# A change to a kernel

A Trainium2 kernel in raw Bass. Each change is traced through the code before it is run; then its result is given, and at the end why.

## The inputs

From the reference program:

~~~python
kernel_name = 'mk_adaln_d1_jaxref_r8_c0fe92'
~~~

The reference program's inputs, by name, type and shape:

~~~text
L0_attn_hidden_states: float32 [1, 2048, 512]
L0_attn_W_in: float32 [2048, 512]
L0_attn_conv_w: float32 [1024, 4]
L0_attn_conv_b: float32 [1024]
L0_attn_Wx: float32 [64, 1024]
L0_attn_dt_ln_w: float32 [32]
L0_attn_b_ln_w: float32 [16]
L0_attn_c_ln_w: float32 [16]
L0_attn_Wdt: float32 [1024, 32]
L0_attn_dt_bias: float32 [1024]
L0_attn_A: float32 [1024, 16]
L0_attn_D_param: float32 [1024]
L0_attn_W_out: float32 [512, 1024]
L0_ffn_W: float32 [512, 512]
L0_ffn_b: float32 [512]
L0_ffn_A: float32 [512, 32]
L0_ffn_Bmat: float32 [32, 512]
L0_ffn_LiMEs: float32 [8, 32]
L0_c: float32 [1, 512]
L0_wmod: float32 [512, 3072]
~~~

## The kernel

This version passes the check below. Parts that the changes do not touch are left out, as marked.

~~~python
import concourse.bass as bass
from concourse import mybir
from contextlib import ExitStack
L, H, D, NS, R, K = 2048, 512, 1024, 16, 32, 4
E, RANK = 8, 32
P = 128
T = 256
NC = L // T
TT = T // P
DB = D // P
KT = H // P
HB = DB // 2
PAIRS = DB // 2
ITEMS = 2 * NS
BANKS = 2 * ITEMS
USES = 8
GROUP = 2
SLOT_LOADS = NS // GROUP // 2
XP = R + 2 * NS
class Chunk:
    def __init__(self, k, turn, par):
        self.k, self.turn, self.par = k, turn, par
        self.links = {}
    def first(self):
        return isinstance(self.k, int) and self.k == 0
    def later(self, n):
        return not isinstance(self.k, int) or self.k >= n
def static(k):
    return Chunk(k, k // 2, k % 2)
def build(nc, x, w_in, conv_w, conv_b, w_x, dt_w, b_w, c_w, w_dt, dt_bias, a_neg, d_par, w_out,
          ffn_w, ffn_b, ffn_a, bmat, limes, limes_t, cond, wmod, out):
    f32 = mybir.dt.float32
    ALU = mybir.AluOpType
    ACT = mybir.ActivationFunctionType
    AX = mybir.AxisListType.X
    with ExitStack() as ctx:
        def sb(name, *shape):
            return ctx.enter_context(nc.sbuf_tensor(name, list(shape), f32))
        def bank(name):
            return ctx.enter_context(nc.psum_tensor(name, [P, 512], f32))
        def sem(name):
            return ctx.enter_context(nc.semaphore(name))
# ... lines 43 to 54 left out
        an = sb("an", P, NS, DB)
# ... lines 56 to 65 left out
        ident = sb("ident", P, P)
# ... lines 67 to 84 left out
        cn = [sb(f"cn{i}", P, TT, NS) for i in range(2)]
        dt_t = sb("dt_t", R, T)
        b_t = sb("b_t", NS, T)
        delta = [sb(f"delta{i}", P, DB, T) for i in range(2)]
        du = [sb(f"du{i}", P, DB, T) for i in range(2)]
        brow = [sb(f"brow{i}", P, GROUP, T) for i in range(2)]
        drive = [sb(f"drive{i}", P, HB, T) for i in range(2)]
        st = [sb(f"st{i}", P, HB, T) for i in range(2)]
        carry = sb("carry", P, NS, DB)
        acc = [sb(f"acc{i}", P, TT, D) for i in range(2)]
        y = sb("y", P, DB, T)
# ... lines 96 to 102 left out
        bmv = sb("bmv", P, TT, 2)
        brs = sb("brs", P, TT, 2)
        zk = sb("zk", RANK, T)
        zall = sb("zall", RANK, L)
        hs = sb("hs", P, L // P, E)
        ds = sb("ds", P, L // P, E)
        lt = L // P
        tw = [st[0][:, 0:1, :].rearrange("p a t -> p (a t)")[:, i * lt * E:(i + 1) * lt * E]
              .rearrange("p (a b) -> p a b", b=E) for i in range(2)]
        tw += [st[0][:, 1:3, :].rearrange("p a t -> p (a t)")[:, i * lt * E:(i + 1) * lt * E]
               .rearrange("p (a b) -> p a b", b=E) for i in range(3)]
        tmx = sb("tmx", P, 2)
        tmr = sb("tmr", P, 2)
        tm = sb("tm", P, 4, lt)
        b_dram = nc.dram_tensor("b_rows", [2, NS, T], f32, kind="Internal").ap()
        base_dram = nc.dram_tensor("base", [L, H], f32, kind="Internal").ap()
        decay = [bank(f"decay{i}") for i in range(2)]
        stt = [bank(f"stt{i}") for i in range(2)]
        fp = [bank(f"fp{i}") for i in range(2)]
        bp = [bank(f"bp{i}") for i in range(2)]
        def nothing(c, p):
            pass
        def two(b):
            return (b if isinstance(b, bass.AP) else b[:, :]).rearrange("p (a t) -> p a t", a=2)
        w_loaded = [sem(f"w_loaded{i}") for i in range(4)]
        mod_loaded = sem("mod_loaded")
        const_made = sem("const_made")
# ... lines 130 to 158 left out
        decay_ready = sem("decay_ready")
        scan_done = sem("scan_done")
        drive_ready = sem("drive_ready")
        carry_saved = sem("carry_saved")
        st_turned = sem("st_turned")
        y_added = sem("y_added")
        r_full = [sem(f"r_full{i}") for i in range(2)]
        r_used = [sem(f"r_used{i}") for i in range(2)]
# ... lines 167 to 174 left out
        r_vlink = sem("r_vlink")
        r_alink = sem("r_alink")
        base_out = sem("base_out")
        t_link = sem("t_link")
        t_act = sem("t_act")
        t_pe = sem("t_pe")
        t_red = sem("t_red")
        base_in = sem("base_in")
        out_done = sem("out_done")
        GATE_USES = PAIRS // 2
        def before(c, use):
            last = isinstance(c.k, int) and c.k == NC - 1
            return USES * c.k + GATE_USES + use + (GATE_USES if use >= 3 and not last else 0)
        def before_gates(c, use):
            return use if c.first() else USES * c.k - 3 + use
        Y, ATTN, NORM, LIN, ADAPT = 0, 2, 3, 4, 5
        LEAST = -41.0
        F_VLINKS, F_ALINKS, F_GLINKS = 31, 14, 4
        R_VLINKS, R_ALINKS, G_ALINKS = 5, 1, 2 * PAIRS
        class Links:
            def __init__(self, eng, s, per):
                self.eng, self.s, self.per = eng, s, per
            def __call__(self, c, ins, wait=True):
                n = c.links[self.s.name] = c.links.get(self.s.name, 0) + 1
                ins.then_inc(self.s, 1)
                if wait:
                    self.eng.wait_ge(self.s, self.per * c.k + n)
            def close(self, c):
                assert c.links[self.s.name] == self.per, (self.s.name, c.links[self.s.name])
# ... lines 204 to 207 left out
        TAIL_W, TAIL_WT = 19, 5
        wt_all = [ub[0:E, 2 * q:2 * q + 2, :].rearrange("p a b -> p (a b)") for q in range(4)]
        block = ctx.enter_context(nc.Block())
        def over_chunks(eng, front, scan, back, gates):
            c0 = static(0)
            for p in range(ITEMS):
                front(c0, p)
            def chunk(c, prev, nxt):
                for p in range(ITEMS):
                    scan(c, p)
                    if prev is not None:
                        back(prev, p)
                    if nxt is not None:
                        front(nxt, p)
                    gates(c, p)
            chunk(c0, None, static(1))
            chunk(static(1), static(0), static(2))
            with eng.Fori(0, NC // 2 - 2) as m:
                c = [Chunk(2 * m + 1, m, 1), Chunk(2 * m + 2, m + 1, 0), Chunk(2 * m + 3, m + 1, 1),
                     Chunk(2 * m + 4, m + 2, 0)]
                chunk(c[1], c[0], c[2])
                chunk(c[2], c[1], c[3])
            chunk(static(NC - 2), static(NC - 3), static(NC - 1))
            last = static(NC - 1)
            chunk(last, static(NC - 2), None)
            return last
        @block.sync
        def _(sp):
            def load(dst, src, s):
                sp.dma_start(dst, src).then_inc(s, 16)
            def value(e):
                return e if isinstance(e, int) else sp.snap(e)
# ... lines 240 to 273 left out
            def scan(c, p):
                if p == 0:
                    rows(c, 0)
                    rows(c, 1)
                elif p % (2 * GROUP) == 0 and p + 2 * GROUP < ITEMS:
                    rows(c, p // (2 * GROUP) + 1)
            def rows(c, g):
                if g == 0:
                    sp.wait_ge(b_out, 16 * c.k + 16)
                if g >= 2 or c.later(1):
                    sp.wait_ge(drive_ready, ITEMS * c.k + 2 * GROUP * (g - 1))
                load(brow[g % 2][:], b_dram[c.par, GROUP * g:GROUP * (g + 1), :][None].broadcast_to([P, GROUP, T]),
                     brow_in[g % 2])
            def back(c, p):
                if p == 0:
                    at = value(c.k * T)
                    if c.later(1):
                        sp.wait_ge(base_out, 16 * c.k)
                    else:
                        sp.wait_ge(folded, 3)
                    load(xr[:], x[0, bass.ds(at, T), :].rearrange("(t p) h -> p t h", p=P), xr_in)
                if p == 31:
                    at, done = value(c.k * T), value(before(c, LIN) + 1)
                    for s in r_used:
                        sp.wait_ge(s, done)
                    load(base_dram[bass.ds(at, T), :].rearrange("(t p) h -> p t h", p=P), xr[:], base_out)
            last = over_chunks(sp, front, scan, back, nothing)
            for p in range(ITEMS):
                back(last, p)
            sp.wait_ge(base_out, 16 * NC)
            sp.wait_ge(y_added, BANKS * NC)
            for q, b in enumerate(base_tiles):
                load(b, base_dram[q * 512:(q + 1) * 512, :].rearrange("(t p) h -> p t h", p=P), base_in)
            for q, b in enumerate(base_tiles):
                sp.wait_ge(out_ready, 4 * (q + 1))
                load(out[0, q * 512:(q + 1) * 512, :].rearrange("(t p) h -> p t h", p=P), b, out_done)
            sp.wait_ge(out_done, 16 * len(base_tiles))
        @block.tensor
        def _(pe):
            def mm(o, a, b, start=True, stop=True):
                return nc.tensor.matmul(o, a, b, start=start, stop=stop)
# ... lines 315 to 331 left out
            def free(c, b, u):
                if u or c.later(1):
                    pe.wait_ge(f_used[b], USES * c.k + u)
            def rfree(b, uses):
                if not isinstance(uses, int) or uses:
                    pe.wait_ge(r_used[b], uses)
            def front(c, p):
# ... lines 339 to 387 left out
                if 26 <= p < 26 + PAIRS:
                    i = p - 26
                    b = i % 2
                    if i == 0:
                        pe.wait_ge(f_used[1], USES * c.k + 6)
                    free(c, b, 6 + i // 2)
                    for j in range(2):
                        last = mm(two(fp[b])[:, j, :], wdt[:, (2 * i + j) * P:(2 * i + j + 1) * P], dt_t[:])
                    last.then_inc(f_full[b], 1)
            def scan(c, p):
                item, h = ITEMS * c.k + p, p % 2
                pe.wait_ge(scan_done, 2 * item + 2)
                for tt in range(TT):
                    if p or c.later(1):
                        pe.wait_ge(y_added, 2 * item + tt - 1)
                    for j in range(HB):
                        last = nc.tensor.transpose(stt[tt][:, j * P:(j + 1) * P],
                                                   st[h][:, j, tt * P:(tt + 1) * P], ident[:])
                    last.then_inc(st_turned, 1)
            def back(c, p):
                if p < PAIRS:
                    i = p
                    if i == 0:
                        pe.wait_ge(y_added, BANKS * c.k + BANKS)
                    rfree(i % 2, before(c, Y + i // 2))
                    for j in range(2):
                        for tt in range(TT):
                            last = nc.tensor.transpose(
                                two(bp[i % 2])[:, j, tt * P:(tt + 1) * P],
                                acc[c.par][:, tt, (2 * i + j) * P:(2 * i + j + 1) * P], ident[:])
                    last.then_inc(r_full[i % 2], 1)
                if 6 <= p < 14:
                    if p == 6:
                        rfree(0, before(c, ATTN))
                        rfree(1, before(c, ATTN))
                        if c.first():
                            pe.wait_ge(folded, 3)
                    tt, part = divmod(p - 6, 4)
                    for i in (2 * part, 2 * part + 1):
                        last = mm(bp[tt][:, :], y[:, i, tt * P:(tt + 1) * P], wout[:, i, :], i == 0, i == DB - 1)
                    if part == 3:
                        last.then_inc(r_full[tt], 1)
                if p == 23:
                    pe.wait_ge(r_xn, c.k + 1)
                    for b in range(2):
                        rfree(b, before(c, NORM))
                        for j in range(2):
                            for tt in range(TT):
                                last = nc.tensor.transpose(
                                    two(bp[b])[:, j, tt * P:(tt + 1) * P],
                                    x2[1 - c.par][:, tt, (2 * b + j) * P:(2 * b + j + 1) * P], ident[:])
                        last.then_inc(r_full[b], 1)
                if 25 <= p < 29:
                    if p == 25:
                        rfree(0, before(c, LIN))
                        rfree(1, before(c, LIN))
                    tt, part = divmod(p - 25, 2)
                    for q in (2 * part, 2 * part + 1):
                        mm(bp[tt][:, :], h2t[c.par][:, q, tt * P:(tt + 1) * P], fw[:, q, :], q == 0, False)
                    if part:
                        mm(bp[tt][:, :], ones[0:1, :], fb[:], False, True).then_inc(r_full[tt], 1)
                if p == 29:
                    rfree(0, before(c, ADAPT))
                    for tt in range(TT):
                        for q in range(KT):
                            mm(bp[0][:, tt * E:(tt + 1) * E], h2t[c.par][:, q, tt * P:(tt + 1) * P], fw8[:, q, :], q == 0, False)
                        mm(bp[0][:, tt * E:(tt + 1) * E], ones[0:1, :], fb8[:], False, True)
                    for q in range(KT):
                        last = mm(bp[0][0:RANK, T:2 * T], fa[:, q, :], h2t[c.par][:, q, :], q == 0, q == KT - 1)
                    last.then_inc(r_full[0], 1)
                if p == 31:
                    rfree(0, before(c, ADAPT) + 1)
                    rfree(1, before(c, ADAPT))
                    for tt in range(TT):
                        last = mm(bp[1][:, tt * E:(tt + 1) * E], zk[:, tt * P:(tt + 1) * P], limt[:])
                    last.then_inc(r_full[1], 1)
            def gates(c, p):
                if 14 <= p < 14 + DB:
                    i, j = divmod(p - 14, 2)
                    if c.first() and p == 14:
                        pe.wait_ge(w_loaded[2], 16)
                    if j == 0:
                        rfree(i % 2, before_gates(c, i // 2))
                    for q in range(KT):
                        last = mm(two(bp[i % 2])[:, j, :], win[:, q, D + (2 * i + j) * P:D + (2 * i + j + 1) * P],
                                  ht_in[c.par][:, q, :], q == 0, q == KT - 1)
                    if j:
                        last.then_inc(r_full[i % 2], 1)
            last_c = over_chunks(pe, front, scan, back, gates)
            for p in range(ITEMS):
                back(last_c, p)
            pe.wait_ge(t_link, TAIL_W)
            pe.wait_ge(f_used[0], USES * NC)
            pe.wait_ge(f_used[1], USES * NC)
            banks = [fp[0], fp[1], decay[0], decay[1]]
            for q in range(4):
                for i in range(4):
                    last = nc.tensor.transpose(banks[q][0:E, i * P:(i + 1) * P], tw[0][:, 4 * q + i, :], ident[:])
# ... lines 486 to 489 left out
            for q in range(4):
                pe.wait_ge(t_act, TAIL_WT + q + 1)
                mm(pbanks[q][0:RANK, :], lim[:], wt_all[q]).then_inc(t_pe, 1)
            for i in range(L // P):
# ... lines 494 to 499 left out
        def _(act):
            A = nc.scalar.activation
# ... lines 502 to 512 left out
            def front(c, p):
# ... lines 514 to 552 left out
                if p == 25:
# ... lines 554 to 557 left out
                    A(dt_t[:], fp[1][0:R, 0:T], ACT.Copy)
                    A(b_t[:], fp[1][0:NS, T:2 * T], ACT.Copy).then_inc(f_used[1], 1)
                if 27 <= p < 27 + PAIRS:
                    i = p - 27
                    b = i % 2
                    dl, e = delta[c.par], du[c.par]
                    act.wait_ge(f_full[b], USES * k + 7 + i // 2)
                    if c.later(2):
                        act.wait_ge(decay_ready, BANKS * (k - 1))
                        act.wait_ge(drive_ready, ITEMS * (k - 1))
                    for j in range(2):
                        m = 2 * i + j
                        A(e[:, m, :], two(fp[b])[:, j, :], ACT.Abs, bias=dtb[:, m:m + 1])
                        last = A(dl[:, m, :], two(fp[b])[:, j, :], ACT.Relu, bias=dtb[:, m:m + 1])
                    last.then_inc(f_used[b], 1)
                    act.wait_ge(f_used[b], USES * k + 7 + i // 2)
                    s = slice(2 * i, 2 * i + 2)
                    flink(c, A(e[:, s, :], e[:, s, :], ACT.Exp, scale=-1.0))
                    A(e[:, s, :], e[:, s, :], ACT.Ln, bias=1.0).then_inc(f_ln, 1)
                if p == ITEMS - 1:
                    flink.close(c)
            def scan(c, p):
                n, h = divmod(p, 2)
                if n == 0:
                    act.wait_ge(f_du, PAIRS * c.k + 2 * h + 2)
                for b in range(2):
                    if p or c.later(1):
                        act.wait_ge(scan_done, BANKS * c.k + 2 * p + b - 1)
                    for j in range(2):
                        m = HB * h + 2 * b + j
                        last = A(two(decay[b])[:, j, :], delta[c.par][:, m, :], ACT.Exp,
                                 scale=an[:, n, m:m + 1])
                    last.then_inc(decay_ready, 1)
            def back(c, p):
                k = c.k
                if p == 16:
                    act.wait_ge(r_var, k + 1)
                    rlink(c, A(brs[:, :, 0], bmv[:, :, 1], ACT.Ln))
                    A(brs[:, :, 0], brs[:, :, 0], ACT.Exp, scale=-0.5).then_inc(r_rstd, 1)
                if p == 24:
                    for b in range(2):
                        act.wait_ge(r_full[b], before(c, NORM) + 1)
                        for j in range(2):
                            q = 2 * b + j
                            last = A(h2t[c.par][:, q, :], two(bp[b])[:, j, :], ACT.Identity,
                                     scale=mcol[:, 3, q:q + 1], bias=mcol[:, 2, q:q + 1])
                        last.then_inc(r_used[b], 1)
                if p == 30:
                    act.wait_ge(r_full[0], before(c, ADAPT) + 1)
                    if c.later(1):
                        act.wait_ge(r_full[1], before(c, Y))
                    A(hs[:, bass.ds(TT * k, TT), :], bp[0][:, 0:TT * E].rearrange("p (a b) -> p a b", a=TT), ACT.Copy)
                    A(zall[:, bass.ds(T * k, T)], bp[0][0:RANK, T:2 * T], ACT.Copy)
                    A(zk[:], bp[0][0:RANK, T:2 * T], ACT.Copy).then_inc(r_used[0], 1)
                if p == 31:
                    act.wait_ge(r_full[1], before(c, ADAPT) + 1)
                    A(ds[:, bass.ds(TT * k, TT), :], bp[1][:, 0:TT * E].rearrange("p (a b) -> p a b", a=TT),
                      ACT.Copy).then_inc(r_used[1], 1)
                    rlink.close(c)
            def gates(c, p):
                k = c.k
                if p in (16, 18, 20, 22):
                    i = (p - 16) // 2
                    s = slice(2 * i, 2 * i + 2)
                    act.wait_ge(r_full[i % 2], before_gates(c, i // 2) + 1)
                    A(y[:, s, :], two(bp[i % 2]), ACT.Copy).then_inc(r_used[i % 2], 1)
                if p in (19, 21, 23, 25):
                    i = (p - 19) // 2
                    act.wait_ge(g_cut, PAIRS * k + i + 1)
                    glink(c, A(ge[i % 2][:], ge[i % 2][:], ACT.Exp, scale=-1.0))
                    glink(c, A(ge[i % 2][:], ge[i % 2][:], ACT.Ln, bias=1.0))
                    A(ge[i % 2][:], ge[i % 2][:], ACT.Exp, scale=-1.0).then_inc(g_s, 1)
                if p == ITEMS - 1:
                    glink.close(c)
# ... lines 632 to 635 left out
            act.wait_ge(r_used[1], USES * NC)
            A(tw[0][:], hs[:], ACT.Abs, scale=odd[:]).then_inc(t_act, 1)
            A(tw[1][:], ds[:], ACT.Abs, scale=odd[:]).then_inc(t_act, 1)
            act.wait_ge(t_link, 8)
            A(tw[2][:], tw[2][:], ACT.Exp).then_inc(t_act, 1)
            act.wait_ge(t_link, 13)
            A(tw[3][:], tw[3][:], ACT.Exp, scale=-2.0).then_inc(t_act, 1)
            act.wait_ge(t_act, 4)
            A(tw[3][:], tw[3][:], ACT.Identity, bias=1.0).then_inc(t_act, 1)
            banks = [fp[0], fp[1], decay[0], decay[1]]
            for q in range(4):
                act.wait_ge(t_pe, q + 1)
                A(wt_all[q], banks[q][0:E, :], ACT.Copy).then_inc(t_act, 1)
        @block.gpsimd
        def _(gp):
            G = nc.gpsimd
            G.memset(ident[:], 0.0).then_inc(setup_link, 1)
            G.memset(ones[:], 1.0).then_inc(const_made, 1)
            gp.wait_ge(setup_link, 1)
            G.affine_select(out=ident[:], in_=ident[:], compare_op=ALU.not_equal, fill=1.0, base=0,
                            pattern=[[-1, P]], channel_multiplier=1).then_inc(const_made, 1)
            G.memset(upre[:, :, 0:K - 1], 0.0)
            G.memset(carry[:], 0.0).then_inc(const_made, 1)
            gp.wait_ge(const_made, 3)
            gp.wait_ge(w_loaded[0], w_all[0])
            for i in range(DB):
                G.tensor_scalar(diag_d[:, i, :], ident[:], dp[:, i:i + 1], 1.0, ALU.mult, ALU.mult)
            G.tensor_scalar(wdt[:], wdt[:], dtw[:], 1.0, ALU.mult, ALU.mult).then_inc(folded, 1)
            glink = Links(gp, f_glink, F_GLINKS)
            def fold():
                gp.wait_ge(w_loaded[3], w_all[3])
                gp.wait_ge(mod_made, 3)
                G.tensor_copy(fw8[:], fw[:, :, 0:E])
                G.tensor_copy(fb8[:], fb[:, 0:E]).then_inc(folded, 1)
                gp.wait_ge(folded, 2)
                G.tensor_tensor(wout[:], wout[:], gbc[:, 0:1, :].broadcast_to([P, DB, H]), ALU.mult)
                G.tensor_tensor(fw[:], fw[:], gbc[:, 1:2, :].broadcast_to([P, KT, H]), ALU.mult)
                G.tensor_tensor(fb[:], fb[:], gbc[0:1, 1, :], ALU.mult)
                G.tensor_tensor(bm[:], bm[:], gbc[0:RANK, 1, :], ALU.mult).then_inc(folded, 1)
            def front(c, p):
                if 28 <= p < 28 + PAIRS:
                    i = p - 28
                    s = slice(2 * i, 2 * i + 2)
                    gp.wait_ge(f_ln, PAIRS * c.k + i + 1)
                    glink(c, G.tensor_tensor(delta[c.par][:, s, :], delta[c.par][:, s, :], du[c.par][:, s, :], ALU.add))
                    G.tensor_tensor(du[c.par][:, s, :], delta[c.par][:, s, :], ub[:, s, :],
                                    ALU.mult).then_inc(f_du, 1)
                if p == ITEMS - 1:
                    glink.close(c)
            def scan(c, p):
                n, h = divmod(p, 2)
                item = ITEMS * c.k + p
                if n % GROUP == 0 and h == 0:
                    g = n // GROUP
                    gp.wait_ge(brow_in[g % 2], 16 * SLOT_LOADS * c.k + 16 * (g // 2) + 16)
                if n == 0:
                    gp.wait_ge(f_du, PAIRS * c.k + 2 * h + 2)
                if n or c.later(1):
                    gp.wait_ge(scan_done, 2 * item - 2)
                G.tensor_tensor(drive[h][:], du[c.par][:, HB * h:HB * (h + 1), :],
                                brow[(n // GROUP) % 2][:, n % GROUP:n % GROUP + 1, :].broadcast_to([P, HB, T]),
                                ALU.mult).then_inc(drive_ready, 1)
                if n or c.later(1):
                    m = n - 1 if n else NS - 1
                    G.tensor_copy(carry[:, m, HB * h:HB * (h + 1)], st[h][:, :, T - 1]).then_inc(carry_saved, 1)
                if c.first() and p == 4:
                    fold()
            last_c = over_chunks(gp, front, scan, nothing, nothing)
            gp.wait_ge(t_link, 2)
            G.partition_all_reduce(tmr[:], tmx[:], P, bass.bass_isa.ReduceOp.max).then_inc(t_red, 1)
        @block.vector
        def _(dve):
            V = nc.vector
            steps = [0]
            def link0(ins):
                steps[0] += 1
                ins.then_inc(setup_v, 1)
                dve.wait_ge(setup_v, steps[0])
# ... lines 714 to 808 left out
            def add_states(k, par, n, h):
                item = ITEMS * k + 2 * n + h
                for tt in range(TT):
                    dve.wait_ge(st_turned, 2 * item + tt + 1)
                    if n:
                        dve.wait_ge(y_added, 2 * item + tt - 3)
                    else:
                        dve.wait_ge(f_used[tt], USES * k + 4 + h)
                        dve.wait_ge(f_bc, k + 1)
                    o = acc[par][:, tt, h * 512:(h + 1) * 512]
                    V.scalar_tensor_tensor(o, stt[tt][:, :], cn[par][:, tt, n:n + 1], o, ALU.mult,
                                           ALU.add).then_inc(y_added, 1)
            def scan(c, p):
                n, h = divmod(p, 2)
                item = ITEMS * c.k + p
                dve.wait_ge(drive_ready, item + 1)
                if n or c.later(1):
                    dve.wait_ge(st_turned, 2 * item - 2)
                    dve.wait_ge(carry_saved, item - 1)
                elif h == 0:
                    dve.wait_ge(const_made, 3)
                for b in range(2):
                    dve.wait_ge(decay_ready, 2 * item + b + 1)
                    for j in range(2):
                        m = 2 * b + j
                        last = V.tensor_tensor_scan(st[h][:, m, :], two(decay[b])[:, j, :], drive[h][:, m, :],
                                                    carry[:, n, HB * h + m:HB * h + m + 1], ALU.mult, ALU.add)
                    last.then_inc(scan_done, 1)
                if p:
                    add_states(c.k, c.par, *divmod(p - 1, 2))
                elif c.later(1):
                    add_states(c.k - 1, 1 - c.par, NS - 1, 1)
            def back(c, p):
                k = c.k
                if 1 <= p < 1 + PAIRS:
                    i = p - 1
                    dve.wait_ge(r_full[i % 2], before(c, Y + i // 2) + 1)
                    dve.wait_ge(g_y, PAIRS * k + i + 1)
                    s = slice(2 * i, 2 * i + 2)
                    V.tensor_tensor(y[:, s, :], two(bp[i % 2]), y[:, s, :], ALU.mult).then_inc(r_used[i % 2], 1)
                if p in (11, 15):
                    tt = (p - 11) // 4
                    if tt == 0:
                        dve.wait_ge(xr_in, 16 * k + 16)
                    dve.wait_ge(r_full[tt], before(c, ATTN) + 1)
                    V.tensor_tensor(xr[:, tt, :], bp[tt][:, :], xr[:, tt, :], ALU.add).then_inc(r_used[tt], 1)
                    dve.wait_ge(r_used[tt], before(c, ATTN) + 1)
                    rlink(c, V.bn_stats(bst[:, tt, :], xr[:, tt, :]), tt == 1)
                    if tt:
                        V.memset(unused[:], 0.0)
                        for t2 in range(TT):
                            rlink(c, V.bn_aggr(bmv[:, t2, :], bst[:, t2, :]), t2 == TT - 1)
                        V.tensor_scalar(bmv[:, :, 1], bmv[:, :, 1], 1e-5, None, ALU.add).then_inc(r_var, 1)
                if p == 17:
                    dve.wait_ge(r_rstd, k + 1)
                    rlink(c, V.scalar_tensor_tensor(brs[:, :, 1], bmv[:, :, 0], -1.0, brs[:, :, 0], ALU.mult, ALU.mult))
                    for tt in range(TT):
                        last = V.tensor_scalar(x2[1 - c.par][:, tt, :], xr[:, tt, :], brs[:, tt, 0:1],
                                               brs[:, tt, 1:2], ALU.mult, ALU.add)
                    last.then_inc(r_xn, 1)
                if p in (28, 30):
                    tt = (p - 28) // 2
                    dve.wait_ge(r_full[tt], before(c, LIN) + 1)
                    V.tensor_tensor(xr[:, tt, :], bp[tt][:, :], xr[:, tt, :], ALU.add).then_inc(r_used[tt], 1)
                if p == ITEMS - 1:
                    rlink.close(c)
            def gates(c, p):
                if p in (17, 19, 21, 23):
                    i = (p - 17) // 2
                    s = slice(2 * i, 2 * i + 2)
                    dve.wait_ge(r_used[i % 2], before_gates(c, i // 2) + 1)
                    if i >= 2 or c.later(1):
                        dve.wait_ge(g_y, PAIRS * c.k + i - 1)
                    V.tensor_scalar(ge[i % 2][:], y[:, s, :], LEAST, None, ALU.max).then_inc(g_cut, 1)
                if p in (20, 22, 24, 26):
                    i = (p - 20) // 2
                    s = slice(2 * i, 2 * i + 2)
                    dve.wait_ge(g_s, PAIRS * c.k + i + 1)
                    V.tensor_tensor(y[:, s, :], y[:, s, :], ge[i % 2][:], ALU.mult).then_inc(g_y, 1)
            last_c = over_chunks(dve, front, scan, back, gates)
            add_states(NC - 1, 1, NS - 1, 1)
            for p in range(ITEMS):
                back(last_c, p)
            t = [0]
            def tl(ins):
                t[0] += 1
                ins.then_inc(t_link, 1)
                dve.wait_ge(t_link, t[0])
            def each(v):
                return v[:, :, None].broadcast_to([P, lt, E])
# ... lines 899 to 921 left out
            tl(V.reciprocal(tm[:, 2, :], tm[:, 2, :]))
            tl(V.tensor_tensor(tw[0][:], tw[2][:], each(tm[:, 2, :]), ALU.mult))
            assert t[0] == TAIL_W, t[0]
            pbanks = [bp[0], bp[1], stt[0], stt[1]]
            for q in range(4):
                dve.wait_ge(t_pe, 4 + q + 1)
                z = zall[:, q * 512:(q + 1) * 512].rearrange("p (a b) -> p a b", b=2)
                pm = pbanks[q][0:RANK, :].rearrange("p (a b) -> p a b", b=2)[:, :, 1:2].broadcast_to([RANK, 256, 2])
                V.scalar_tensor_tensor(z, z, 0.5, pm, ALU.mult, ALU.mult).then_inc(t_link, 1)
            dve.wait_ge(base_in, 16 * len(base_tiles))
            banks = [fp[0], fp[1], decay[0], decay[1]]
            for i in range(lt):
                dve.wait_ge(t_pe, 8 + i + 1)
                o = base_tiles[i // 4][:, i % 4, :]
                V.tensor_tensor(o, banks[i % 4][:, :], o, ALU.add).then_inc(out_ready, 1)
INS = ["x", "w_in", "conv_w", "conv_b", "w_x", "dt_w", "b_w", "c_w", "w_dt", "dt_bias", "a_neg", "d_par", "w_out",
       "ffn_w", "ffn_b", "ffn_a", "bmat", "limes", "limes_t", "cond", "wmod"]
def kernel(**inputs):
# ... lines 940 to 943 left out
    def tiles(a):
        return a.reshape(a.shape[0] // P, P, -1).transpose(1, 0, 2)
    def column(a):
        return a.reshape(-1, P).T
    at = "L0_attn_"
# ... lines 949 to 973 left out
    for name in INS:
        a = np.ascontiguousarray(data[name])
        arrays[name] = a
        args.append(nc.dram_tensor(name, a.shape, mybir.dt.from_np(a.dtype), kind="ExternalInput").ap())
    out = nc.dram_tensor("out", (1, L, H), mybir.dt.float32, kind="ExternalOutput").ap()
# ... lines 979 to 982 left out
~~~

## The check

Each version is built for the chip and then run in the instruction-level simulator with its race detector on. The run must end, and the outputs must be finite and agree with the reference within bounds. A version can fail by a data race, a semaphore race, a deadlock, NaN or inf, wrong values, a read of memory that it has not written, or a refusal by the build. The simulator fills memory that was never written with NaN and refuses most reads of bytes that still belong to an earlier tile.

## Change 1, to the kernel above

~~~diff
--- before.py
+++ after.py
@@ -13,6 +13,9 @@
 PAIRS = DB // 2
 ITEMS = 2 * NS
 BANKS = 2 * ITEMS
+RING = 4
+SAVE_LAG = 3
+ADD_LAG = 2
 USES = 8
 GROUP = 2
 SLOT_LOADS = NS // GROUP // 2
@@ -88,8 +91,8 @@
         delta = [sb(f"delta{i}", P, DB, T) for i in range(2)]
         du = [sb(f"du{i}", P, DB, T) for i in range(2)]
         brow = [sb(f"brow{i}", P, GROUP, T) for i in range(2)]
-        drive = [sb(f"drive{i}", P, HB, T) for i in range(2)]
-        st = [sb(f"st{i}", P, HB, T) for i in range(2)]
+        decay = [sb(f"decay{i}", P, HB, 1 + T) for i in range(2)]
+        st = [sb(f"st{i}", P, HB, 1 + T) for i in range(RING)]
         carry = sb("carry", P, NS, DB)
         acc = [sb(f"acc{i}", P, TT, D) for i in range(2)]
         y = sb("y", P, DB, T)
@@ -103,21 +106,19 @@
         bmv = sb("bmv", P, TT, 2)
         brs = sb("brs", P, TT, 2)
         zk = sb("zk", RANK, T)
-        zall = sb("zall", RANK, L)
         hs = sb("hs", P, L // P, E)
         ds = sb("ds", P, L // P, E)
         lt = L // P
-        tw = [st[0][:, 0:1, :].rearrange("p a t -> p (a t)")[:, i * lt * E:(i + 1) * lt * E]
-              .rearrange("p (a b) -> p a b", b=E) for i in range(2)]
-        tw += [st[0][:, 1:3, :].rearrange("p a t -> p (a t)")[:, i * lt * E:(i + 1) * lt * E]
-               .rearrange("p (a b) -> p a b", b=E) for i in range(3)]
+        tw = [st[0][:].rearrange("p a t -> p (a t)")[:, i * lt * E:(i + 1) * lt * E]
+              .rearrange("p (a b) -> p a b", b=E) for i in range(5)]
+        zall = y[0:RANK, :, :].rearrange("p a t -> p (a t)")
         tmx = sb("tmx", P, 2)
         tmr = sb("tmr", P, 2)
-        tm = sb("tm", P, 4, lt)
+        tm = st[1][:].rearrange("p a t -> p (a t)")[:, 0:3 * lt].rearrange("p (a b) -> p a b", b=lt)
         b_dram = nc.dram_tensor("b_rows", [2, NS, T], f32, kind="Internal").ap()
         base_dram = nc.dram_tensor("base", [L, H], f32, kind="Internal").ap()
-        decay = [bank(f"decay{i}") for i in range(2)]
-        stt = [bank(f"stt{i}") for i in range(2)]
+        z_dram = nc.dram_tensor("z", [RANK, L], f32, kind="Internal").ap()
+        stt = [bank(f"stt{i}") for i in range(2 * TT)]
         fp = [bank(f"fp{i}") for i in range(2)]
         bp = [bank(f"bp{i}") for i in range(2)]
         def nothing(c, p):
@@ -175,11 +176,13 @@
         r_vlink = sem("r_vlink")
         r_alink = sem("r_alink")
         base_out = sem("base_out")
+        z_out = sem("z_out")
         t_link = sem("t_link")
         t_act = sem("t_act")
         t_pe = sem("t_pe")
         t_red = sem("t_red")
         base_in = sem("base_in")
+        z_in = sem("z_in")
         out_done = sem("out_done")
         GATE_USES = PAIRS // 2
         def before(c, use):
@@ -293,13 +296,16 @@
                         sp.wait_ge(folded, 3)
                     load(xr[:], x[0, bass.ds(at, T), :].rearrange("(t p) h -> p t h", p=P), xr_in)
                 if p == 31:
-                    at, done = value(c.k * T), value(before(c, LIN) + 1)
-                    for s in r_used:
-                        sp.wait_ge(s, done)
+                    at, done = value(c.k * T), value(before(c, ADAPT) + 1)
+                    sp.wait_ge(r_full[1], done)
                     load(base_dram[bass.ds(at, T), :].rearrange("(t p) h -> p t h", p=P), xr[:], base_out)
+                    load(z_dram[:, bass.ds(at, T)], zk[:], z_out)
             last = over_chunks(sp, front, scan, back, nothing)
             for p in range(ITEMS):
                 back(last, p)
+            sp.wait_ge(z_out, 16 * NC)
+            sp.wait_ge(r_full[0], USES * NC)
+            load(zall, z_dram, z_in)
             sp.wait_ge(base_out, 16 * NC)
             sp.wait_ge(y_added, BANKS * NC)
             for q, b in enumerate(base_tiles):
@@ -396,17 +402,17 @@
                     last.then_inc(f_full[b], 1)
             def scan(c, p):
                 item, h = ITEMS * c.k + p, p % 2
-                pe.wait_ge(scan_done, 2 * item + 2)
+                pe.wait_ge(scan_done, item + 1)
                 for tt in range(TT):
-                    if p or c.later(1):
-                        pe.wait_ge(y_added, 2 * item + tt - 1)
+                    if p >= 2 or c.later(1):
+                        pe.wait_ge(y_added, 2 * item + tt - 3)
                     for j in range(HB):
-                        last = nc.tensor.transpose(stt[tt][:, j * P:(j + 1) * P],
-                                                   st[h][:, j, tt * P:(tt + 1) * P], ident[:])
+                        last = nc.tensor.transpose(stt[TT * h + tt][:, j * P:(j + 1) * P],
+                                                   st[p % RING][:, j, 1 + tt * P:1 + (tt + 1) * P], ident[:])
                     last.then_inc(st_turned, 1)
             def back(c, p):
-                if p < PAIRS:
-                    i = p
+                if 2 <= p < 2 + PAIRS:
+                    i = p - 2
                     if i == 0:
                         pe.wait_ge(y_added, BANKS * c.k + BANKS)
                     rfree(i % 2, before(c, Y + i // 2))
@@ -416,18 +422,18 @@
                                 two(bp[i % 2])[:, j, tt * P:(tt + 1) * P],
                                 acc[c.par][:, tt, (2 * i + j) * P:(2 * i + j + 1) * P], ident[:])
                     last.then_inc(r_full[i % 2], 1)
-                if 6 <= p < 14:
-                    if p == 6:
+                if 7 <= p < 15:
+                    if p == 7:
                         rfree(0, before(c, ATTN))
                         rfree(1, before(c, ATTN))
                         if c.first():
                             pe.wait_ge(folded, 3)
-                    tt, part = divmod(p - 6, 4)
+                    tt, part = divmod(p - 7, 4)
                     for i in (2 * part, 2 * part + 1):
                         last = mm(bp[tt][:, :], y[:, i, tt * P:(tt + 1) * P], wout[:, i, :], i == 0, i == DB - 1)
                     if part == 3:
                         last.then_inc(r_full[tt], 1)
-                if p == 23:
+                if p == 24:
                     pe.wait_ge(r_xn, c.k + 1)
                     for b in range(2):
                         rfree(b, before(c, NORM))
@@ -437,16 +443,16 @@
                                     two(bp[b])[:, j, tt * P:(tt + 1) * P],
                                     x2[1 - c.par][:, tt, (2 * b + j) * P:(2 * b + j + 1) * P], ident[:])
                         last.then_inc(r_full[b], 1)
-                if 25 <= p < 29:
-                    if p == 25:
+                if 26 <= p < 30:
+                    if p == 26:
                         rfree(0, before(c, LIN))
                         rfree(1, before(c, LIN))
-                    tt, part = divmod(p - 25, 2)
+                    tt, part = divmod(p - 26, 2)
                     for q in (2 * part, 2 * part + 1):
                         mm(bp[tt][:, :], h2t[c.par][:, q, tt * P:(tt + 1) * P], fw[:, q, :], q == 0, False)
                     if part:
                         mm(bp[tt][:, :], ones[0:1, :], fb[:], False, True).then_inc(r_full[tt], 1)
-                if p == 29:
+                if p == 30:
                     rfree(0, before(c, ADAPT))
                     for tt in range(TT):
                         for q in range(KT):
@@ -462,9 +468,9 @@
                         last = mm(bp[1][:, tt * E:(tt + 1) * E], zk[:, tt * P:(tt + 1) * P], limt[:])
                     last.then_inc(r_full[1], 1)
             def gates(c, p):
-                if 14 <= p < 14 + DB:
-                    i, j = divmod(p - 14, 2)
-                    if c.first() and p == 14:
+                if 15 <= p < 15 + DB:
+                    i, j = divmod(p - 15, 2)
+                    if c.first() and p == 15:
                         pe.wait_ge(w_loaded[2], 16)
                     if j == 0:
                         rfree(i % 2, before_gates(c, i // 2))
@@ -479,7 +485,7 @@
             pe.wait_ge(t_link, TAIL_W)
             pe.wait_ge(f_used[0], USES * NC)
             pe.wait_ge(f_used[1], USES * NC)
-            banks = [fp[0], fp[1], decay[0], decay[1]]
+            banks = [fp[0], fp[1], stt[2], stt[3]]
             for q in range(4):
                 for i in range(4):
                     last = nc.tensor.transpose(banks[q][0:E, i * P:(i + 1) * P], tw[0][:, 4 * q + i, :], ident[:])
@@ -563,7 +569,7 @@
                     dl, e = delta[c.par], du[c.par]
                     act.wait_ge(f_full[b], USES * k + 7 + i // 2)
                     if c.later(2):
-                        act.wait_ge(decay_ready, BANKS * (k - 1))
+                        act.wait_ge(decay_ready, ITEMS * (k - 1))
                         act.wait_ge(drive_ready, ITEMS * (k - 1))
                     for j in range(2):
                         m = 2 * i + j
@@ -578,23 +584,23 @@
                     flink.close(c)
             def scan(c, p):
                 n, h = divmod(p, 2)
+                if c.first() and n == 0:
+                    act.wait_ge(const_made, 3)
                 if n == 0:
                     act.wait_ge(f_du, PAIRS * c.k + 2 * h + 2)
-                for b in range(2):
-                    if p or c.later(1):
-                        act.wait_ge(scan_done, BANKS * c.k + 2 * p + b - 1)
-                    for j in range(2):
-                        m = HB * h + 2 * b + j
-                        last = A(two(decay[b])[:, j, :], delta[c.par][:, m, :], ACT.Exp,
-                                 scale=an[:, n, m:m + 1])
-                    last.then_inc(decay_ready, 1)
+                if p >= 2 or c.later(1):
+                    act.wait_ge(scan_done, ITEMS * c.k + p - 1)
+                for j in range(HB):
+                    m = HB * h + j
+                    last = A(decay[h][:, j, 1:], delta[c.par][:, m, :], ACT.Exp, scale=an[:, n, m:m + 1])
+                last.then_inc(decay_ready, 1)
             def back(c, p):
                 k = c.k
-                if p == 16:
+                if p == 17:
                     act.wait_ge(r_var, k + 1)
                     rlink(c, A(brs[:, :, 0], bmv[:, :, 1], ACT.Ln))
                     A(brs[:, :, 0], brs[:, :, 0], ACT.Exp, scale=-0.5).then_inc(r_rstd, 1)
-                if p == 24:
+                if p == 25:
                     for b in range(2):
                         act.wait_ge(r_full[b], before(c, NORM) + 1)
                         for j in range(2):
@@ -602,27 +608,26 @@
                             last = A(h2t[c.par][:, q, :], two(bp[b])[:, j, :], ACT.Identity,
                                      scale=mcol[:, 3, q:q + 1], bias=mcol[:, 2, q:q + 1])
                         last.then_inc(r_used[b], 1)
-                if p == 30:
+                if p == 31:
                     act.wait_ge(r_full[0], before(c, ADAPT) + 1)
                     if c.later(1):
                         act.wait_ge(r_full[1], before(c, Y))
+                        act.wait_ge(z_out, 16 * k)
                     A(hs[:, bass.ds(TT * k, TT), :], bp[0][:, 0:TT * E].rearrange("p (a b) -> p a b", a=TT), ACT.Copy)
-                    A(zall[:, bass.ds(T * k, T)], bp[0][0:RANK, T:2 * T], ACT.Copy)
                     A(zk[:], bp[0][0:RANK, T:2 * T], ACT.Copy).then_inc(r_used[0], 1)
-                if p == 31:
                     act.wait_ge(r_full[1], before(c, ADAPT) + 1)
                     A(ds[:, bass.ds(TT * k, TT), :], bp[1][:, 0:TT * E].rearrange("p (a b) -> p a b", a=TT),
                       ACT.Copy).then_inc(r_used[1], 1)
                     rlink.close(c)
             def gates(c, p):
                 k = c.k
-                if p in (16, 18, 20, 22):
-                    i = (p - 16) // 2
+                if p in (17, 19, 21, 23):
+                    i = (p - 17) // 2
                     s = slice(2 * i, 2 * i + 2)
                     act.wait_ge(r_full[i % 2], before_gates(c, i // 2) + 1)
                     A(y[:, s, :], two(bp[i % 2]), ACT.Copy).then_inc(r_used[i % 2], 1)
-                if p in (19, 21, 23, 25):
-                    i = (p - 19) // 2
+                if p in (20, 22, 24, 26):
+                    i = (p - 20) // 2
                     act.wait_ge(g_cut, PAIRS * k + i + 1)
                     glink(c, A(ge[i % 2][:], ge[i % 2][:], ACT.Exp, scale=-1.0))
                     glink(c, A(ge[i % 2][:], ge[i % 2][:], ACT.Ln, bias=1.0))
@@ -642,7 +647,7 @@
             A(tw[3][:], tw[3][:], ACT.Exp, scale=-2.0).then_inc(t_act, 1)
             act.wait_ge(t_act, 4)
             A(tw[3][:], tw[3][:], ACT.Identity, bias=1.0).then_inc(t_act, 1)
-            banks = [fp[0], fp[1], decay[0], decay[1]]
+            banks = [fp[0], fp[1], stt[2], stt[3]]
             for q in range(4):
                 act.wait_ge(t_pe, q + 1)
                 A(wt_all[q], banks[q][0:E, :], ACT.Copy).then_inc(t_act, 1)
@@ -655,6 +660,8 @@
             G.affine_select(out=ident[:], in_=ident[:], compare_op=ALU.not_equal, fill=1.0, base=0,
                             pattern=[[-1, P]], channel_multiplier=1).then_inc(const_made, 1)
             G.memset(upre[:, :, 0:K - 1], 0.0)
+            for b in decay:
+                G.memset(b[:, :, 0:1], 0.0)
             G.memset(carry[:], 0.0).then_inc(const_made, 1)
             gp.wait_ge(const_made, 3)
             gp.wait_ge(w_loaded[0], w_all[0])
@@ -690,14 +697,20 @@
                     gp.wait_ge(brow_in[g % 2], 16 * SLOT_LOADS * c.k + 16 * (g // 2) + 16)
                 if n == 0:
                     gp.wait_ge(f_du, PAIRS * c.k + 2 * h + 2)
-                if n or c.later(1):
-                    gp.wait_ge(scan_done, 2 * item - 2)
-                G.tensor_tensor(drive[h][:], du[c.par][:, HB * h:HB * (h + 1), :],
+                w = st[p % RING]
+                if p >= RING or c.later(1):
+                    gp.wait_ge(st_turned, 2 * item - 6)
+                    gp.wait_ge(carry_saved, item - 3)
+                if p >= SAVE_LAG or c.later(1):
+                    gp.wait_ge(scan_done, item - SAVE_LAG + 1)
+                G.tensor_tensor(w[:, :, 1:], du[c.par][:, HB * h:HB * (h + 1), :],
                                 brow[(n // GROUP) % 2][:, n % GROUP:n % GROUP + 1, :].broadcast_to([P, HB, T]),
-                                ALU.mult).then_inc(drive_ready, 1)
-                if n or c.later(1):
-                    m = n - 1 if n else NS - 1
-                    G.tensor_copy(carry[:, m, HB * h:HB * (h + 1)], st[h][:, :, T - 1]).then_inc(carry_saved, 1)
+                                ALU.mult)
+                G.tensor_copy(w[:, :, 0], carry[:, n, HB * h:HB * (h + 1)]).then_inc(drive_ready, 1)
+                if p >= SAVE_LAG or c.later(1):
+                    m, g = divmod((p - SAVE_LAG) % ITEMS, 2)
+                    G.tensor_copy(carry[:, m, HB * g:HB * (g + 1)],
+                                  st[(p - SAVE_LAG) % RING][:, :, T]).then_inc(carry_saved, 1)
                 if c.first() and p == 4:
                     fold()
             last_c = over_chunks(gp, front, scan, nothing, nothing)
@@ -816,38 +829,30 @@
                         dve.wait_ge(f_used[tt], USES * k + 4 + h)
                         dve.wait_ge(f_bc, k + 1)
                     o = acc[par][:, tt, h * 512:(h + 1) * 512]
-                    V.scalar_tensor_tensor(o, stt[tt][:, :], cn[par][:, tt, n:n + 1], o, ALU.mult,
+                    V.scalar_tensor_tensor(o, stt[TT * h + tt][:, :], cn[par][:, tt, n:n + 1], o, ALU.mult,
                                            ALU.add).then_inc(y_added, 1)
             def scan(c, p):
                 n, h = divmod(p, 2)
                 item = ITEMS * c.k + p
                 dve.wait_ge(drive_ready, item + 1)
-                if n or c.later(1):
-                    dve.wait_ge(st_turned, 2 * item - 2)
-                    dve.wait_ge(carry_saved, item - 1)
-                elif h == 0:
-                    dve.wait_ge(const_made, 3)
-                for b in range(2):
-                    dve.wait_ge(decay_ready, 2 * item + b + 1)
-                    for j in range(2):
-                        m = 2 * b + j
-                        last = V.tensor_tensor_scan(st[h][:, m, :], two(decay[b])[:, j, :], drive[h][:, m, :],
-                                                    carry[:, n, HB * h + m:HB * h + m + 1], ALU.mult, ALU.add)
-                    last.then_inc(scan_done, 1)
-                if p:
-                    add_states(c.k, c.par, *divmod(p - 1, 2))
+                dve.wait_ge(decay_ready, item + 1)
+                w = st[p % RING][:].rearrange("p a t -> p (a t)")
+                V.tensor_tensor_scan(w, decay[h][:].rearrange("p a t -> p (a t)"), w, 0.0, ALU.mult,
+                                     ALU.add).then_inc(scan_done, 1)
+                if p >= ADD_LAG:
+                    add_states(c.k, c.par, *divmod(p - ADD_LAG, 2))
                 elif c.later(1):
-                    add_states(c.k - 1, 1 - c.par, NS - 1, 1)
+                    add_states(c.k - 1, 1 - c.par, *divmod(p - ADD_LAG + ITEMS, 2))
             def back(c, p):
                 k = c.k
-                if 1 <= p < 1 + PAIRS:
-                    i = p - 1
+                if 3 <= p < 3 + PAIRS:
+                    i = p - 3
                     dve.wait_ge(r_full[i % 2], before(c, Y + i // 2) + 1)
                     dve.wait_ge(g_y, PAIRS * k + i + 1)
                     s = slice(2 * i, 2 * i + 2)
                     V.tensor_tensor(y[:, s, :], two(bp[i % 2]), y[:, s, :], ALU.mult).then_inc(r_used[i % 2], 1)
-                if p in (11, 15):
-                    tt = (p - 11) // 4
+                if p in (12, 16):
+                    tt = (p - 12) // 4
                     if tt == 0:
                         dve.wait_ge(xr_in, 16 * k + 16)
                     dve.wait_ge(r_full[tt], before(c, ATTN) + 1)
@@ -859,34 +864,35 @@
                         for t2 in range(TT):
                             rlink(c, V.bn_aggr(bmv[:, t2, :], bst[:, t2, :]), t2 == TT - 1)
                         V.tensor_scalar(bmv[:, :, 1], bmv[:, :, 1], 1e-5, None, ALU.add).then_inc(r_var, 1)
-                if p == 17:
+                if p == 18:
                     dve.wait_ge(r_rstd, k + 1)
                     rlink(c, V.scalar_tensor_tensor(brs[:, :, 1], bmv[:, :, 0], -1.0, brs[:, :, 0], ALU.mult, ALU.mult))
                     for tt in range(TT):
                         last = V.tensor_scalar(x2[1 - c.par][:, tt, :], xr[:, tt, :], brs[:, tt, 0:1],
                                                brs[:, tt, 1:2], ALU.mult, ALU.add)
                     last.then_inc(r_xn, 1)
-                if p in (28, 30):
-                    tt = (p - 28) // 2
+                if p in (29, 31):
+                    tt = (p - 29) // 2
                     dve.wait_ge(r_full[tt], before(c, LIN) + 1)
                     V.tensor_tensor(xr[:, tt, :], bp[tt][:, :], xr[:, tt, :], ALU.add).then_inc(r_used[tt], 1)
                 if p == ITEMS - 1:
                     rlink.close(c)
             def gates(c, p):
-                if p in (17, 19, 21, 23):
-                    i = (p - 17) // 2
+                if p in (18, 20, 22, 24):
+                    i = (p - 18) // 2
                     s = slice(2 * i, 2 * i + 2)
                     dve.wait_ge(r_used[i % 2], before_gates(c, i // 2) + 1)
                     if i >= 2 or c.later(1):
                         dve.wait_ge(g_y, PAIRS * c.k + i - 1)
                     V.tensor_scalar(ge[i % 2][:], y[:, s, :], LEAST, None, ALU.max).then_inc(g_cut, 1)
-                if p in (20, 22, 24, 26):
-                    i = (p - 20) // 2
+                if p in (21, 23, 25, 27):
+                    i = (p - 21) // 2
                     s = slice(2 * i, 2 * i + 2)
                     dve.wait_ge(g_s, PAIRS * c.k + i + 1)
                     V.tensor_tensor(y[:, s, :], y[:, s, :], ge[i % 2][:], ALU.mult).then_inc(g_y, 1)
             last_c = over_chunks(dve, front, scan, back, gates)
-            add_states(NC - 1, 1, NS - 1, 1)
+            for p in range(ITEMS - ADD_LAG, ITEMS):
+                add_states(NC - 1, 1, *divmod(p, 2))
             for p in range(ITEMS):
                 back(last_c, p)
             t = [0]
@@ -922,6 +928,7 @@
             tl(V.reciprocal(tm[:, 2, :], tm[:, 2, :]))
             tl(V.tensor_tensor(tw[0][:], tw[2][:], each(tm[:, 2, :]), ALU.mult))
             assert t[0] == TAIL_W, t[0]
+            dve.wait_ge(z_in, 16)
             pbanks = [bp[0], bp[1], stt[0], stt[1]]
             for q in range(4):
                 dve.wait_ge(t_pe, 4 + q + 1)
@@ -929,7 +936,7 @@
                 pm = pbanks[q][0:RANK, :].rearrange("p (a b) -> p a b", b=2)[:, :, 1:2].broadcast_to([RANK, 256, 2])
                 V.scalar_tensor_tensor(z, z, 0.5, pm, ALU.mult, ALU.mult).then_inc(t_link, 1)
             dve.wait_ge(base_in, 16 * len(base_tiles))
-            banks = [fp[0], fp[1], decay[0], decay[1]]
+            banks = [fp[0], fp[1], stt[2], stt[3]]
             for i in range(lt):
                 dve.wait_ge(t_pe, 8 + i + 1)
                 o = base_tiles[i // 4][:, i % 4, :]
~~~

### Trace

1. The hunks in order.
 - Constants RING=4, SAVE_LAG=3, ADD_LAG=2.
 - SBUF: `drive` goes, `decay` moves from PSUM to SBUF [P,4,257] x2, `st` becomes [P,4,257] x4.
 - `zall` becomes a view of `y`, `tm` a view of `st[1]`, `tw` views of `st[0]`; new DRAM `z_dram`; PSUM `stt` grows to 4.
 - Semaphores `z_out`, `z_in`.
 - SP: `xr` store waits on `r_full[1]`; `zk` stored; `zall` loaded in the tail.
 - PE: scan transposes use the ring and 4 banks; back and gates move to later p; tail banks change.
 - ACT: decay into SBUF, one `decay_ready` per item; back and gates shift; `zk` waits `z_out`.
 - Pool: zero columns, ring writes, carry copies.
 - DVE: one flat scan, adds lag by two, shifts, `z_in` wait.

2. Space and banks. Removed per partition: drive 8192 + st 8192 + zall 8192 + tm 256 = 24832 bytes. Added: decay 2*4112 + st 4*4112 = 24672. By these sizes SBUF shrinks by 160 bytes. PSUM: stt 4 + fp 2 + bp 2 = 8 banks.

3. Is the flat scan the same recurrence? The row is 4*257 = 1028 elements. Column 0 of each block has decay 0 (`G.memset(b[:, :, 0:1], 0.0)`), and data column 0 holds the carry, so state = 0*previous + carry, then columns 1..256 follow. Every column is written: ACT writes `1:`, Pool writes `1:` and 0. The previous state is finite, so 0*previous adds no NaN. Output and second input are the same addresses; the Trainium skill's Vector page gives two-tensor operations no two-port mode, so no second half is written early. All operands start at partition 0. PE reads `1 + tt*P`, and the save reads column T = 256, the last time step.

4. Ring slots on Pool. At item i the slot was last used by i-4. `gp.wait_ge(st_turned, 2 * item - 6)` is exactly both transposes of items 0..i-4. `carry_saved` i-3 counts saves 0..i-4, issued by step i-1. At item 4 these are 2 and 1; at item 32, 58 and 29; at item 255, 504 and 252. The save of i-3 waits `scan_done` i-2, i.e. that scan. For p=0 of a later chunk, (-3)%32 = 29 gives n=14, h=1 and slot 1, the right item because 32%4 = 0.

5. Does Pool read the carry before it lands? Item i reads the state saved for i-32, count i-31, while the wait demands i-3, so completion is covered even across Q7 cores. The first chunk reads the memset, guarded by `gp.wait_ge(const_made, 3)`. The drive multiply has no increment of its own, but `drive_ready` sits on the copy after it; each Q7 core takes its share in order and completion joins all eight, so the multiply is finished too.

6. ACT decay: slot h was last read by scan i-2; the wait `ITEMS * c.k + p - 1` is i-1 scans. DVE waits `decay_ready` item+1. The front wait becomes `ITEMS * (k - 1)`, equal to chunks 0..k-2 at one increment each. At k=2 that is 32.

7. PE and DVE adds. Bank 2h+tt was last read by the add of i-2, count 2(i-2)+tt+1 = 2i+tt-3, which is the PE wait. The accumulation into `o` has the same bound. DVE adds i-2 after scan i, so PE at item i waits only for DVE step i. Is there a cycle? DVE scan i needs Pool i, which needs PE i-4; PE i needs DVE scan i and add i-2, which needs PE i-2. It closes. At p=0 and 1 the previous chunk's items 30 and 31 are added; `back` on PE starts at p=2 waiting BANKS*(k+1), met at DVE p=1. After the last chunk the loop 30, 31 supplies the remaining four counts.

8. Shifted stages. bp order stays Y (2..5), ATTN (7..14), gates (15..22), NORM 24, LIN 26..29, ADAPT 30 and 31. PE 7 waits DVE 6; gate i=1 at PE 17 waits DVE 16; ACT 17,19,21,23 follow gate completions at PE 16,18,20,22. DVE 18, ACT 20, DVE 21 keep the chain. PE 24 needs ACT 23 and DVE 18; ACT 25, PE 26. PE 30 needs DVE 29; PE 31 needs DVE 31 and ACT 31's `zk`; ACT 31 then waits PE 31. DVE 31 needs only PE 29. No engine waits for a later step of its own.

9. Does SP store `xr` too early now that the two `r_used` waits are gone? `r_full[1]` at ADAPT+1 is raised by PE p=31, after `rfree(1, before(c, ADAPT))` (DVE's second LIN add) and PE p=30's `rfree(0, before(c, ADAPT))` (the first). `rfree(0, before(c, ADAPT) + 1)` covers ACT's `zk` write. Hence both stores are ordered. The next `zk` write waits `z_out` 16*k and `r_full[1]`, covering DMA and PE readers; only one z store is ever in flight.

10. `zall` in `y`: 8*256 = 2048 = L columns. The load waits for all z stores and for `r_full[0]` 64; before(last, ADAPT)+1 = 56+2+5+1 = 64, the last use, after PE's ATTN reads of `y`. DVE then waits `z_in` 16. Ordered.

11. Tail views of `st`. `tw` needs 640 of 1028 columns, `tm` 48. The last Pool save, at item 255, reads `st[0][:, :, 256]` of item 252, flat columns 256, 513, 770, 1027. Nothing but Pool waits on that final `carry_saved`, and `drive_ready` 256 precedes it. Can ACT overwrite it? ACT's early writes are tw[0] and tw[1], columns 0..255, which stop one short. Columns 256 and 513 lie in tw[2] and tw[4]. Pool's `partition_all_reduce` comes after the save and raises `t_red`. The lines where DVE first writes tw[2] and tw[4] are left out; ACT touches tw[2] only after `t_link` 8, against Pool's 2, which fits a write after `t_red`. This is the thinnest point. PE's last st[0] reads precede `r_full[1]`, which ACT's p=31 copy awaited. Slot 1's last save, item 249, precedes `drive_ready` 253, so `tm` is clear.

12. Tail banks stt[2], stt[3] are free after `t_link` TAIL_W, which DVE reaches after its last adds; stt[0] and stt[1] stay in pbanks, distinct. The printed `tm` indices reach 2, within three rows.

13. The counts, slots and order close. Riskiest new access: tw[2] over the column that the final carry save reads, closed by the reduction that raises `t_red` behind it, with the DVE side of it unseen. Next is the `xr` and `zk` stores, closed by `sp.wait_ge(r_full[1], done)`. The forecast is a pass.

Verdict before the run: it passes the check (chance of passing: 82 in 100).

### Result

The version passed the check.

## Why change 1 passed

A near version failed with a data race:

~~~text
RaceCondition: Single-core race (core 0)
WRITE(st0) without proper synchronization with prior op READ(st0) which is Pool instruction #38, but this WRITE is only synchronized with Pool instructions through #33.
Prior Instruction I-6890 :  PL TensorCopy out=[dt.float32@carry_set:[[128, 128], [1, 4]]] in=[dt.float32@st0_set+256:[[1028, 128], [257, 4]]]  update:S[carry_saved]++1
Current Instruction I-6894 :  PL TensorTensor wait:S[scan_done]>=2 out=[dt.float32@st0_set+1:[[1028, 128], [257, 4], [1, 256]]] in=[dt.float32@du0_set:[[2048, 128], [1, 1024]], dt.float32@brow1_set:[[512, 128], [0, 4], [1, 256]]] op=AluOpType.mult 
~~~

From that version to this one:

~~~diff
--- before.py
+++ after.py
@@ -701,6 +701,5 @@
                 if p >= RING or c.later(1):
                     gp.wait_ge(st_turned, 2 * item - 6)
-                if c.later(1):
-                    gp.wait_ge(carry_saved, item - ITEMS + 1)
+                    gp.wait_ge(carry_saved, item - 3)
                 if p >= SAVE_LAG or c.later(1):
                     gp.wait_ge(scan_done, item - SAVE_LAG + 1)
~~~

Without a wait, a Pool step can refill a ring slot whose last column an already issued save may still be copying into `carry`. With SAVE_LAG=3 and RING=4, item 0's save is issued in step 3 and step 4 rewrites the same slot.

The line that keeps this right is `gp.wait_ge(carry_saved, item - 3)`. At item 4 it asks for 1, the save of item 0; in general it covers saves 0..item-4.

The near version had only `gp.wait_ge(carry_saved, item - ITEMS + 1)`, and only under `c.later(1)`. That protects the carry about to be read, not the slot, and the first chunk had no such wait. Its message matches: the TensorCopy reads `st0_set+256` into the first carry columns (item 0). The TensorTensor then writes `st0_set+1`, using `brow1_set` and `scan_done>=2`, which is item 4.

`scan_done` 2 reaches back only to the copy that raised `drive_ready` to 2. By counting, that copy is #33; the save is #38.

The rule comes from the message: a Pool write needs synchronization, such as a semaphore path, with an earlier Pool read of the same bytes. The Trainium skill's GPSIMD page says consecutive Pool instructions are no barrier between different cores. Here both operands start at partition 0 and each core keeps its own partitions, so harm on a chip from the near version is doubtful (not run).

The trace in hindsight. The forecast was right. Step 4 decided it: it recounts the slot's last readers and finds `carry_saved` item-3 exactly sufficient.

Step 11 is false in "Slot 1's last save, item 249, precedes `drive_ready` 253". That save is issued in step 252, after the copy that raises `drive_ready` to 253; it precedes 254. The conclusion stands, since step 253 waits for `carry_saved` 250. Step 11 is also wrong that Pool waits on the final `carry_saved`: there are 253 saves, Pool's last wait asks for 252, and no printed wait covers the last one, so only the `t_red` argument does.

Step 11 also rested on left-out lines for DVE's writes of tw[2] and tw[4]; the pass settles that for the simulator. Step 3 rests on the Vector page's rule that the two-port modes need a single source; the page's mode tables do not name the scan, and the pass leaves the chip open. Step 13 ranked the tail view riskiest, while the near run failed at the ring refill.

To carry over. When a change turns buffers into a ring with a lagged save on the same Pool engine, count each slot's last reader, the save included, and check that a semaphore wait before the refill covers it from the first reuse on.
